# A change to a kernel

A Trainium2 kernel in raw Bass. Each change is traced through the code before it is run; then its result is given, and at the end why.

## The inputs

The reference program's inputs, by name, type and shape:

~~~text
L0_attn_x: float32 [2, 2048, 256]
L0_attn_f_in_w: float32 [1160, 256]
L0_attn_f_conv_w: float32 [640, 4]
L0_attn_f_conv_b: float32 [640]
L0_attn_f_dt_bias: float32 [8]
L0_attn_f_A_log: float32 [8]
L0_attn_f_Dp: float32 [8]
L0_attn_f_norm_w: float32 [512]
L0_attn_f_out_w: float32 [256, 512]
L0_attn_b_in_w: float32 [1160, 256]
L0_attn_b_conv_w: float32 [640, 4]
L0_attn_b_conv_b: float32 [640]
L0_attn_b_dt_bias: float32 [8]
L0_attn_b_A_log: float32 [8]
L0_attn_b_Dp: float32 [8]
L0_attn_b_norm_w: float32 [512]
L0_attn_b_out_w: float32 [256, 512]
L0_ffn_q_w: float32 [256, 256]
L0_ffn_k_w: float32 [256, 256]
L0_ffn_v_w: float32 [256, 256]
L0_ffn_out_w: float32 [256, 256]
L0_ffn_gate_w: float32 [256, 256]
L0_ffn_gate_b: float32 [256]
L0_ffn_scale_w: float32 [16, 16]
L0_ffn_n1_g: float32 [256]
L0_ffn_n1_b: float32 [256]
L0_ffn_n2_g: float32 [256]
L0_ffn_n2_b: float32 [256]
L0_ffn_moe_gate_w: float32 [256, 8]
L0_ffn_moe_gate_b: float32 [8]
L0_ffn_w1: float32 [8, 256, 512]
L0_ffn_b1: float32 [8, 512]
L0_ffn_ln_g: float32 [8, 512]
L0_ffn_ln_b: float32 [8, 512]
L0_ffn_w2: float32 [8, 512, 256]
L0_ffn_b2: float32 [8, 256]
L0_ffn_res_scale: float32 [8]
~~~

## The kernel

This version passes the check below. Parts that the changes do not touch are left out, as marked.

~~~python
from contextlib import ExitStack
import concourse.bass as bass
from concourse import mybir
from concourse.alu_op_type import AluOpType as ALU
F32 = mybir.dt.float32
BF16 = mybir.dt.bfloat16
U32 = mybir.dt.uint32
ACT = mybir.ActivationFunctionType
AX_X = mybir.AxisListType.X
P = 128
BATCH, SEQ, D = 2, 2048, 256
TOK = BATCH * SEQ
NCH = TOK // P
KD = D // P
BLK = 512
CPB = BLK // P
NBLK = TOK // BLK
BPS = SEQ // BLK
DI, NST, NH, HP = 512, 64, 8, 64
CI = DI // P
CX = (DI + 2 * NST) // P
TAPS = 4
EPS = 1e-5
AH, HD = 16, 16
NE, FF = 8, 512
FT = FF // P
class Signal:
    def __init__(self, sem, events, by):
        self.sem, self.events, self.by, self.raised = sem, list(events), by, 0
        self.value = {e: by * (i + 1) for i, e in enumerate(self.events)}
    def up(self, *event):
        e = event[0] if len(event) == 1 else event
        assert self.events[self.raised] == e, (self.events[self.raised], e)
        self.raised += 1
        return self.sem, self.by
    def at(self, *event):
        return self.sem, self.value[event[0] if len(event) == 1 else event]
    def all(self):
        return self.at(*self.events[-1]) if isinstance(self.events[-1], tuple) else self.at(self.events[-1])
# ... lines 40 to 42 left out
    def up(self):
        self.n += 1
        return self.sem, 1
    def last(self, back=0):
        return self.sem, self.n - back
class Sems:
    def __init__(self, nc):
        self.nc, self.raised = nc, []
    def engine(self, name):
        self.raised.append(self.nc.alloc_semaphore(name))
        return self.raised[-1]
    def events(self, name, events):
        return Signal(self.engine(name), events, 1)
    def own(self, name):
        return Own(self.engine(name))
    def dma(self, name, events):
        return Signal(self.nc.alloc_semaphore(name), events, 16)
# ... lines 60 to 63 left out
def heads(ap, n, w):
    return ap.rearrange("p (h q) -> p h q", h=n, q=w)
def over_last(ap, w):
    return ap.unsqueeze(2).to_broadcast([ap.shape[0], ap.shape[1], w])
def over_mid(ap, n):
    return ap.unsqueeze(1).to_broadcast([ap.shape[0], n, ap.shape[1]])
# ... lines 70 to 88 left out
def norm_and_steps(nc, sems, ctx, K, io, xnT, sp, cum_dram, w_in, chan, loaded):
    def sb(name, shape, dt=F32):
        return ctx.enter_context(nc.sbuf_tensor(name, shape, dt))
    def ps(name, shape, dt=F32):
        return ctx.enter_context(nc.psum_tensor(name, shape, dt))
# ... lines 94 to 106 left out
    cum = sp["cum"]
# ... lines 108 to 111 left out
    flip = ps("flip_psum", [P, NCH * NH])
    cump = ps("cum_psum", [P, 2, NCH * NH])
# ... lines 114 to 117 left out
    order = list(lagged((("stats", 0), ("turn", 1), ("steps", 2)), NBLK))
    turns = [(b, k) for b in range(NBLK) for k in range(KD)]
    x_load = [sems.dma(f"x_load{b}", [0]) for b in range(NBLK)]
    const_load = sems.dma("const_load", [0])
# ... lines 122 to 130 left out
    own = sems.own("stage1_vector")
    with nc.Block() as block:
        @block.sync
        def _(sp_):
            for b in range(NBLK):
                c = slice(b * CPB, (b + 1) * CPB)
                nc.sync.dma_start(x[:, c, :], xv[:, c, :]).then_inc(*x_load[b].up(0))
            for d in range(2):
                nc.sync.dma_start(chan[d][:, :], io[f"chan{d}"]).then_inc(*loaded["chan"].up(d))
            nc.sync.dma_start(w_in[:, :, :], io["w_in0"]).then_inc(*loaded["w_in"].up(0))
            sp_.wait_ge(*dve_steps.at("cum_t"))
            nc.sync.dma_start(cum_dram.rearrange("(a p) t -> p a t", p=P),
# ... lines 143 to 149 stand in the diff
            for b, k in turns:
                act.wait_ge(*turned.at(b, k))
                nc.scalar.copy(xnT[:, k, b * BLK:(b + 1) * BLK], tbank[(b * KD + k) % 3][:, :]).then_inc(*x_t.up(b, k))
            act.wait_ge(*dve_steps.at("softplus_in"))
            nc.scalar.activation(tmp[:, :, :], tmp[:, :, :], ACT.Exp).then_inc(*act_steps.up("exp"))
# ... lines 155 to 189 left out
            nc.tensor.matmul(flip[:, :], K["flip"], tmp[:, 1, :], start=True, stop=True).then_inc(*pe_steps.up("flip"))
            pe.wait_ge(*dve_steps.at("da"))
            nc.tensor.matmul(flat(cump), K["upto"], flat(da), start=True, stop=True).then_inc(*pe_steps.up("cum"))
            nc.tensor.matmul(flat(totp), K["ones"], flat(da), start=True, stop=True).then_inc(*pe_steps.up("tot"))
# ... lines 194 to 196 left out
                    t = nc.tensor.transpose(cum_t[:, d, k, :], cum[:, d, k * P:(k + 1) * P], K["ident"])
            t.then_inc(*pe_steps.up("cum_t"))
        @block.vector
        def _(ve):
# ... lines 201 to 219 left out
            bias = [dt_bias[:, d * NH:(d + 1) * NH].unsqueeze(1).to_broadcast([P, NCH, NH]) for d in range(2)]
# ... lines 221 to 236 left out
            nc.vector.scalar_tensor_tensor(sp["dt"][:, :, :], raw[:, :, :], 0.0, lg[:, :, :],
                                           ALU.max, ALU.add).then_inc(*own.up())
            ve.wait_ge(*own.last())
            for d in range(2):
                v = nc.vector.tensor_tensor(g3(da, d), g3(sp["dt"], d),
                                            neg_a[:, d * NH:(d + 1) * NH].unsqueeze(1).to_broadcast([P, NCH, NH]),
                                            ALU.mult)
# ... lines 244 to 250 stand in the diff
                                    ALU.subtract).then_inc(*dve_steps.up("rest"))
            ve.wait_ge(*pe_steps.at("cum_t"))
            nc.vector.tensor_copy(cumT[:, :, :, :], cum_t[:, :, :, :]).then_inc(*dve_steps.up("cum_t"))
        @block.gpsimd
        def _(po):
# ... lines 256 to 258 left out
BLOCKS = [(d, b, j) for d in range(2) for b in range(BATCH) for j in range(BPS)]
NB = len(BLOCKS)
NQ = NB * CPB
TILES_AT = [4, 0, 5], [1, 2, 6], [3, 7], [8]
def mamba_order():
# ... lines 264 to 266 left out
    for q in range(NQ):
        n, j = divmod(q, CPB)
        last, more, follows = j == CPB - 1, n + 1 < NB, q + 1 < NQ
# ... lines 270 to 288 left out
        if follows and last:
            yield "products", n + 1, q + 1
    yield "project_out", NB - 1, NQ - 1
def starts(q):
    return q % CPB == 0 and BLOCKS[q // CPB][2] == 0
def block_at(n):
    d, b, j = BLOCKS[n]
    return b * BPS + (j if d == 0 else BPS - 1 - j)
# ... lines 297 to 302 stand in the diff
    return slice(a + width - 1, a - 1 if a else None, -1)
def mamba(nc, sems, ctx, K, io, to_dram, cum_dram, xnT, sp, w_in, chan, loaded, acc):
    def sb(name, shape, dt=F32):
        return ctx.enter_context(nc.sbuf_tensor(name, shape, dt))
    def ps(name, shape, dt=F32):
        return ctx.enter_context(nc.psum_tensor(name, shape, dt))
    w_out = [sb(f"w_out{d}", [P, CI, D]) for d in range(2)]
    pre = sb("conv_in", [P, CX, TAPS - 1 + BLK])
    xs = sb("x_conv", [P, 2, CI, BLK])
    bc = sb("bc_conv", [P, BLK])
# ... lines 313 to 325 stand in the diff
    ce = sb("c_decayed", [P, 2, BLK])
    S = sb("state", [P, 2, DI // 2])
    ms = sb("mean_square", [P, 2])
    rrms = sb("rrms", [P, 2])
    rot = [ps(f"rot{i}", [P, BLK]) for i in range(3)]
    gb = ps("gb_psum", [P, BLK])
    xt = ps("xt_psum", [P, BLK])
    up = ps("state_psum", [P, BLK])
    yp = [ps(f"y_psum{i}", [P, BLK]) for i in range(2)]
# ... lines 335 to 341 stand in the diff
    chunks = lambda what: [q for _, q in of(what)]
    tiles = of("project")
    users = []
    for what, n, x in order:
# ... lines 346 to 352 stand in the diff
    def scan_of(what, d, q):
# ... lines 354 to 367 stand in the diff
    c_spread = sems.events("c_decay_ready", [q for q in chunks("decays_to") if not starts(q)])
    m_exp = sems.events("decay_ready", chunks("decays"))
    bc_ready = sems.events("bc_ready", [n for n, _ in of("silu_x")])
    x_ready = sems.events("x_ready", [n for n, _ in of("silu_x")])
    z_ready = sems.events("z_ready", [n for n, _ in of("silu_z")])
    acc_act = sems.events("rows_stored", [q for q in range(NQ) if BLOCKS[q // CPB][0] == 0])
    scaled = sems.events("w_out_scaled", range(2))
    conv = sems.events("convolved", [(n, c) for n, c in tiles if c < CX])
    halo = sems.events("halo_ready", [(0, c) for c in range(CX)] + [(n + 1, c) for n, c in tiles
                                                                         if c < CX and n + 1 < NB])
    z_dve = sems.events("z_stored_vector", [(n, c) for n, c in tiles if c == CX + CI - 1])
    x_dt = sems.events("x_dt_ready", chunks("products"))
# ... lines 380 to 404 stand in the diff
            for d in range(2):
                nc.sync.dma_start(w_out[d][:, :, :], io[f"w_out{d}"]).then_inc(*w_out_load[d].up(0))
            sp_.wait_ge(*loaded["zeros"].at(0))
            for k in range(KD):
                nc.sync.dma_start(to_dram.rearrange("(t p) (k c) -> p t k c", p=P, k=KD)[:, :, k, :],
                                  over_mid(K["zeros"], TILES)).then_inc(*loaded["zero_rows"].up(k))
# ... lines 411 to 425 stand in the diff
                d, sl, ch = BLOCKS[n][0], n % 2, slice(x % CPB * P, (x % CPB + 1) * P)
                q, two = x, x % 2
                if what == "project":
# ... lines 429 to 439 stand in the diff
                                             stop=(k == KD - 1))
                    m.then_inc(*projected.up(n, c))
                if what == "products":
# ... lines 443 to 449 stand in the diff
                    for c in range(CI):
                        t = nc.tensor.transpose(xt[:, c * P:(c + 1) * P], xs[:, sl, c, ch], K["ident"])
                    t.then_inc(*products_x.up(q))
# ... lines 453 to 459 stand in the diff
                                             xdt[:, two, h * HP:(h + 1) * HP], M[:, two, h * P:(h + 1) * P],
                                             start=(h < 2), stop=starts(q), skip_group_check=True)
                    if not starts(q):
                        pe.wait_ge(*c_ready.at(q))
                        pe.wait_ge(*s_ready.at(q - 1))
                        for h in range(NH):
                            o, j = halves[h % 2], h // 2
                            m = nc.tensor.matmul(yp[two][o, j * P:(j + 1) * P], S[o, 1 - two, j * HP:(j + 1) * HP],
                                                 ce[o, two, j * P:(j + 1) * P], start=False, stop=True,
                                                 skip_group_check=True)
                    m.then_inc(*y_summed.up(q))
                    pe.wait_ge(*b_ready.at(q))
                    pe.wait_ge(*x_w.at(q))
                    for r in range(2):
                        m = nc.tensor.matmul(up[halves[r], 0:DI // 2], btok[:, two, :],
                                             xw[:, two, :].rearrange("p (j r c) -> p j r c", r=2, c=HP)[:, :, r, :],
                                             start=True, stop=True, skip_group_check=True)
# ... lines 477 to 491 stand in the diff
            for what, n, x in order:
                d, sl, q, two = BLOCKS[n][0], n % 2, x, x % 2
# ... lines 494 to 507 stand in the diff
                    if n >= 2 and x == CX:
                        act.wait_ge(*gated.at((n - 1) * CPB - 1))
                    nc.scalar.copy(zs[:, sl, x - CX, :], bank["tile", n, x][:, :]).then_inc(*z_act.up(n, x))
                if what == "silu_x":
                    act.wait_ge(*conv.at(n, CI))
# ... lines 513 to 517 left out
                    nc.scalar.activation(CT[0:NST, sl, :], bc[NST:P, :], ACT.Silu)
                    nc.scalar.activation(CT[NST:P, sl, :], bc[NST:P, :], ACT.Silu).then_inc(*bc_ready.up(n))
                    act.wait_ge(*conv.at(n, CI - 1))
                    nc.scalar.activation(xs[:, sl, :, :], xs[:, sl, :, :], ACT.Silu).then_inc(*x_ready.up(n))
                if what == "silu_z":
# ... lines 523 to 544 stand in the diff
                    nc.scalar.mul(acc[:, chunk_at(q), :], bank["rows", q][:, 0:D],
                                  rrms[:, two:two + 1]).then_inc(*acc_act.up(q))
# ... lines 547 to 552 stand in the diff
                    v = nc.vector.tensor_scalar_mul(w_out[d][:, c, :], w_out[d][:, c, :], nw(d, c))
                v.then_inc(*scaled.up(d))
            for c in range(CX):
                nc.vector.memset(pre[:, c, 0:TAPS - 1], 0.0).then_inc(*halo.up(0, c))
            for what, n, x in order:
                d, sl, ch = BLOCKS[n][0], n % 2, slice(x % CPB * P, (x % CPB + 1) * P)
# ... lines 559 to 572 stand in the diff
                            h = nc.vector.tensor_copy(pre[:, c, 0:TAPS - 1], pre[:, c, BLK:])
                        else:
                            h = nc.vector.memset(pre[:, c, 0:TAPS - 1], 0.0)
                        h.then_inc(*halo.up(n + 1, c))
                if what == "project" and x == CX + CI - 1:
# ... lines 578 to 588 stand in the diff
                        ve.wait_ge(*x_w.at(q - 2))
# ... lines 590 to 603 stand in the diff
                        v = nc.vector.tensor_copy(S[:, two, :], up[:, 0:DI // 2])
                    else:
                        ve.wait_ge(*s_decayed.at(q))
# ... lines 607 to 628 stand in the diff
                        ve.wait_ge(*rooted.at(q))
                        g = chunk_at(q)
                        nc.vector.scalar_tensor_tensor(acc[:, g, :], bank["rows", q][:, 0:D], rrms[:, two:two + 1],
                                                       acc[:, g, :], ALU.mult, ALU.add).then_inc(*acc_dve.up(q))
        @block.gpsimd
        def _(po):
            for what, n, x in order:
                d, sl, ch = BLOCKS[n][0], n % 2, slice(x % CPB * P, (x % CPB + 1) * P)
                q, two = x, x % 2
                if what == "products":
# ... lines 639 to 641 left out
                    nc.gpsimd.tensor_tensor(heads(xw[:, two, :], NH, HP), heads(xdt[:, two, :], NH, HP),
                                            over_last(scan_of("eto", d, q), HP), ALU.mult).then_inc(*x_w.up(q))
                    if not starts(q):
                        po.wait_ge(*c_spread.at(q))
# ... lines 646 to 657 stand in the diff
                        po.wait_ge(*y_summed.at(q - 1))
                        nc.gpsimd.tensor_tensor(heads(S[:, two, :], NH // 2, HP), heads(S[:, 1 - two, :], NH // 2, HP),
                                                over_last(scan_of("etot", d, q), HP),
# ... lines 661 to 667 stand in the diff
                    nc.gpsimd.tensor_tensor(sq[:, two, 0:2, :], sq[:, two, 0:2, :], sq[:, two, 2:4, :],
                                            ALU.add).then_inc(*pool_own.up())
                    po.wait_ge(*pool_own.last())
                    nc.gpsimd.tensor_tensor(sq[:, two, 0, :], sq[:, two, 0, :], sq[:, two, 1, :],
                                            ALU.add).then_inc(*squared.up(q))
                if what == "project_out":
                    po.wait_ge(*mean_read.at(q))
# ... lines 675 to 684 left out
HG = 4
# ... lines 686 to 689 left out
GROUPS = [(b, g) for b in range(BATCH) for g in range(NG)]
# ... lines 691 to 694 left out
class Stacks:
    def __init__(self, nc, sems, scope, srcT):
        def sb(name, shape, dt=F32):
            return scope.enter_context(nc.sbuf_tensor(name, shape, dt))[:]
# ... lines 699 to 706 left out
        self.ones = sb("ones_row", [MROWS, P], BF16)
        self.qk_dram = nc.dram_tensor("qk_rows", (2, P, 3, SEQ), BF16, kind="Internal").ap()
        blocks = [(n, s) for n in range(len(GROUPS)) for s in range(SB)]
        halves = [(n, j) for n in range(len(GROUPS)) for j in range(2)]
        self.loaded = sems.dma("w_qk_load", range(2))
        self.one = sems.events("ones_row_ready", [0])
        self.ones_in = sems.dma("ones_fill", [0])
        self.projected = sems.events("qk_projected", blocks)
# ... lines 715 to 749 left out
        for s, x, _, q in S.blocks(j):
# ... lines 751 to 767 left out
        for s, x, p, _ in S.blocks(j):
# ... lines 769 to 772 left out
        for s, x, p, _ in S.blocks(j):
# ... lines 774 to 784 left out
    (_, x0, _, q0), (_, x1, _, q1) = S.blocks(j)
# ... lines 786 to 795 left out
        for s, x, p, _ in S.blocks(j):
# ... lines 797 to 799 left out
        for s, x, p, _ in S.blocks(j):
# ... lines 801 to 804 left out
    for s, _, p, q in S.blocks(j):
# ... lines 806 to 809 left out
        for kind, row, of in (("q", 0, q), ("k", w, k)):
            nc.sync.dma_start(S.qk_dram[n % 2, row:row + w, :, s * BLK:(s + 1) * BLK],
                              p[of, :, :]).then_inc(*S.saved[s].up(n, kind))
def stack_on_sync(nc, sp_, S, n, t, scored):
# ... lines 814 to 819 left out
    for kind, dst, base, part in (("q", S.qs, 0, Q_TERMS[t]), ("k", S.ks, HG * HD, K_TERMS[t])):
        rows = S.qk_dram[slot, base:base + HG * HD, part, :].rearrange("(h r) c -> r h c", h=HG)
        nc.sync.dma_start(dst[t * HD:(t + 1) * HD, slot, :, :], rows).then_inc(*S.stacked[slot].up(n, t, kind))
def residual_and_values(nc, sems, ctx, K, io, mixed, srcT, S, V, src_mv, src_rstd, x1_dram, x1_saved):
    def sb(name, shape, dt=F32):
        return ctx.enter_context(nc.sbuf_tensor(name, shape, dt))
    def ps(name, shape, dt=F32):
        return ctx.enter_context(nc.psum_tensor(name, shape, dt))
# ... lines 828 to 841 left out
    order = []
# ... lines 843 to 852 left out
    users = [(what, n, j, i) for what, n, j, i in order if what in ("project", "scale")]
    bank = {u: sbank[i % 2] for i, u in enumerate(users)}
    before = {u: users[i - 2] for i, u in enumerate(users) if i >= 2}
    def bank_read(u):
        what, n, j, i = u
        return S.raw_in.at(n, 2 * j + i) if what == "project" else S.ez_in.at(n, j)
# ... lines 859 to 872 left out
    own = sems.own("stage3_vector")
# ... lines 874 to 1038 left out
def attention(nc, sems, ctx, K, S, V, attn):
    def sb(name, shape, dt=F32):
        return ctx.enter_context(nc.sbuf_tensor(name, shape, dt))
    def ps(name, shape, dt=F32):
        return ctx.enter_context(nc.psum_tensor(name, shape, dt))
# ... lines 1044 to 1054 left out
    order = list(attention_order())
    splits = ("project", "scale")
    users = [step for step in order if step[0] in ("max", "turn_rows", "turn_out", *splits)]
    bank = {u: rbank[i % 3] for i, u in enumerate(users)}
    before = {u: users[i - 3] for i, u in enumerate(users) if i >= 3}
# ... lines 1060 to 1078 left out
    def bank_read(step):
        what, n, j, i = step
        if what == "max":
            return maxed.at(n, j, i)
        if what == "turn_rows":
            return rows_stored.at(n)
        if what == "turn_out":
            return divided.at(n)
        return S.raw_in.at(n, 2 * j + i) if what == "project" else S.ez_in.at(n, j)
# ... lines 1088 to 1158 left out
                        t = nc.tensor.transpose(bank[step][:, c * P:(c + 1) * P], pvs[:, c * P:(c + 1) * P], K["ident"])
# ... lines 1160 to 1245 left out
    def sb(name, shape, dt=F32):
        return ctx.enter_context(nc.sbuf_tensor(name, shape, dt))
# ... lines 1248 to 1252 left out
    gb = sb("gate_b", [P, KD])
# ... lines 1254 to 1280 left out
    order = list(lagged((("load", 0), ("turn", 0), ("source", 1), ("gate", 1), ("project", 2), ("norm", 3),
                         ("route", 5), ("turn_xr", 4)), NBLK))
    halves = [(b, i) for b in range(NBLK) for i in range(2)]
# ... lines 1284 to 1291 left out
    gated = sems.events("gated", halves)
# ... lines 1293 to 1305 left out
    own = sems.own("stage5_vector")
# ... lines 1307 to 1404 left out
            nc.tensor.matmul(ranks[:, 0, :, :].rearrange("p g e -> p (g e)"), K["before"], hf, start=True, stop=True,
                             skip_group_check=True)
            nc.tensor.matmul(ranks[:, 1, :, :].rearrange("p g e -> p (g e)"), K["ones"], hf, start=True, stop=True,
                             skip_group_check=True).then_inc(*pe_rank.up(0))
# ... lines 1409 to 1530 left out
def experts(nc, sems, ctx, K, io, tile_w, tile_b, to_dram, from_dram, scattered, saved):
    def sb(name, shape, dt=F32):
        return ctx.enter_context(nc.sbuf_tensor(name, shape, dt))
    def ps(name, shape, dt=F32):
        return ctx.enter_context(nc.psum_tensor(name, shape, dt))
    W = sb("expert_w", [P, RING, WROW])
# ... lines 1537 to 1550 left out
    order = [("fetch", i) for i in range(RING - 2)]
# ... lines 1552 to 1571 left out
    own = sems.own("stage6_vector")
    with nc.Block() as block:
# ... lines 1574 to 1610 left out
                        t = nc.tensor.transpose(tb[two][:, k * P:(k + 1) * P], xg[:, s, k * P:(k + 1) * P], K["ident"])
# ... lines 1612 to 1625 left out
                        t = nc.tensor.transpose(gp[two][:, c * P:(c + 1) * P], hb[:, two, c * P:(c + 1) * P], K["ident"])
# ... lines 1627 to 1637 left out
        def _(act):
            for what, i in order:
# ... lines 1640 to 1645 left out
                if what == "second":
# ... lines 1647 to 1651 left out
                    for c in range(FT):
                        e = nc.scalar.activation(gT[:, two, c, :], gp[two][:, c * P:(c + 1) * P], ACT.Gelu,
                                                 scale=W[:, s, o + c:o + c + 1],
                                                 bias=W[:, s, o + FT + c:o + FT + c + 1])
# ... lines 1656 to 1685 left out
def finish_tokens(nc, sems, ctx, K, io, xr, wsum, pos, from_dram, x1_dram, out, saved):
    def sb(name, shape, dt=F32):
        return ctx.enter_context(nc.sbuf_tensor(name, shape, dt))
# ... lines 1689 to 1696 left out
    order = list(lagged((("weigh", 0), ("center", 1), ("norm2", 2), ("norm2_stats", 3), ("last", 4), ("residual", 5)),
                        NBLK))
# ... lines 1699 to 1710 left out
    own = sems.own("stage7_vector")
    with nc.Block() as block:
# ... lines 1713 to 1723 left out
        def _(po):
# ... lines 1725 to 1730 left out
            for what, b in order:
# ... lines 1732 to 1735 left out
                if what == "norm2":
                    rows = sel[:, b * CPB:(b + 1) * CPB, :]
# ... lines 1738 to 1740 left out
        def _(ve):
            for what, b in order:
                rows = sel[:, b * CPB:(b + 1) * CPB, :]
# ... lines 1744 to 1774 left out
        def _(act):
            nc.scalar.dma_start(rowsv[:, :, :], io["n2"]).then_inc(*n2_load.up(0))
            for what, b in order:
                if what in ("center", "last"):
                    i = norm_of[what]
                    act.wait_ge(*shifted[i].at(b))
                    for c in range(CPB):
                        row = sel[:, b * CPB + c, :]
# ... lines 1783 to 1794 stand in the diff
    i = np.arange(P)
    t["ident"][i, i] = 1
    t["flip"][i, P - 1 - i] = 1
    t["upto"][:] = i[:, None] <= i[None, :]
# ... lines 1799 to 1804 stand in the diff
        sems = Sems(nc)
        x1_dram = nc.dram_tensor("x1_scratch", (P, NCH, D), F32, kind="Internal").ap()
        to_dram = nc.dram_tensor("expert_rows", (TILES * P, D), F32, kind="Internal").ap()
        cum_dram = nc.dram_tensor("cum_rows", (2 * NCH * NH, P), F32, kind="Internal").ap()
        from_dram = nc.dram_tensor("expert_results", (TILES * P, D), F32, kind="Internal").ap()
        def sb(scope, name, shape, dt=F32):
            return scope.enter_context(nc.sbuf_tensor(name, shape, dt))
        main = sb(ctx, "tokens", [P, NCH, D])
# ... lines 1813 to 1833 stand in the diff
                norm_and_steps(nc, sems, stage, K, io, turned, sp, cum_dram, w_in, chan, loaded)
            with ExitStack() as stage:
                mamba(nc, sems, stage, K, io, to_dram, cum_dram, turned, sp, w_in, chan, loaded, main)
        sems.clear()
# ... lines 1838 to 1856 left out
def layout(a):
# ... lines 1858 to 1861 left out
    def rows(v):
# ... lines 1863 to 1897 left out
def kernel(**inputs):
# ... lines 1899 to 1902 left out
    io = {n: nc.dram_tensor("in_" + n, v.shape, mybir.dt.from_np(v.dtype), kind="ExternalInput").ap()
# ... lines 1904 to 1908 left out
~~~

## The check

Each version is built for the chip and then run in the instruction-level simulator with its race detector on. The run must end, and the outputs must be finite and agree with the reference within bounds. A version can fail by a data race, a semaphore race, a deadlock, NaN or inf, wrong values, a read of memory that it has not written, or a refusal by the build. The simulator fills memory that was never written with NaN and refuses most reads of bytes that still belong to an earlier tile.

## Change 1, to the kernel above

~~~diff
--- before.py
+++ after.py
@@ -143,7 +143,8 @@
                               cumT[:, :, :, :].rearrange("p d k t -> p (d k) t")).then_inc(*loaded["cum_rows"].up(0))
         @block.scalar
         def _(act):
-            nc.scalar.dma_start(K["all"], io["consts"]).then_inc(*const_load.up(0))
+            nc.scalar.dma_start(K["all"], io["consts"][:, 0:C_KEPT]).then_inc(*const_load.up(0))
+            nc.scalar.dma_start(K["mask"], io["consts"][:, C_KEPT:]).then_inc(*loaded["mask"].up(0))
             nc.scalar.dma_start(wdt[:, :, :], io["w_dt"]).then_inc(*dt_load.up(0))
             nc.scalar.dma_start(dt_bias[:, :], io["dt_bias"]).then_inc(*dt_load.up(1))
             nc.scalar.dma_start(a_log[:, :], io["a_log"]).then_inc(*dt_load.up(2))
@@ -244,7 +245,6 @@
             v.then_inc(*dve_steps.up("da"))
             ve.wait_ge(*pe_steps.at("cum"))
             nc.vector.tensor_copy(cum[:, :, :], cump[:, :, :]).then_inc(*dve_steps.up("cum"))
-            nc.vector.tensor_scalar_mul(sp["ncum"][:, :, :], cump[:, :, :], -1.0)
             ve.wait_ge(*dve_steps.at("cum"))
             ve.wait_ge(*pe_steps.at("tot"))
             nc.vector.tensor_tensor(rest[:, :, :], totp[:, :, :], cum[:, :, :],
@@ -297,6 +297,8 @@
 def chunk_at(q):
     n, j = divmod(q, CPB)
     return block_at(n) * CPB + (j if BLOCKS[n][0] == 0 else CPB - 1 - j)
+def column(c):
+    return DI + c * P if c < CX else (c - CX) * P
 def span(a, width, backward):
     if not backward:
         return slice(a, a + width)
@@ -313,13 +315,12 @@
     BT = sb("b_t", [NST, 2, BLK])
     CT = sb("c_t", [P, 2, BLK])
     zs = sb("z_gate", [P, 2, CI, BLK])
-    xd = sb("x_skip", [P, 2, CI, P])
-    ypre = sb("y_pre", [P, 2, CI, P])
+    xd = sb("x_skip", [P, 2, CI, BLK])
     yg = sb("y_gated", [P, 2, CI, P])
     sq = sb("y_squares", [P, 2, CI, P])
-    cum = sb("cum_rows_in", [P, 3, NH * P])
+    cum = sb("cum_rows_in", [P, 2, NH * P])
     M = sb("decay", [P, 2, NH * P])
-    gm = sb("cb_masked", [P, 2, P])
+    cum2 = sb("cum_pairs_in", [P, 2, BLK])
     btok = sb("b_tok", [P, 2, NST])
     xdt = sb("x_dt", [P, 2, DI])
     xw = sb("x_w", [P, 2, DI])
@@ -335,7 +336,7 @@
     tap = lambda d, c, i: chan[d][:, c * TAPS + i:c * TAPS + i + 1]
     cbias = lambda d, c: chan[d][:, CX * TAPS + c:CX * TAPS + c + 1]
     o1 = CX * (TAPS + 1)
-    dp = lambda d: chan[d][:, o1:o1 + CI]
+    dp = lambda d, c: chan[d][:, o1 + c:o1 + c + 1]
     nw = lambda d, c: chan[d][:, o1 + CI + c:o1 + CI + c + 1]
     order = list(mamba_order())
     of = lambda *names: [(n, x) for what, n, x in order if what in names]
@@ -346,7 +347,7 @@
         if what == "project":
             users.append(("tile", n, x))
         if what == "project_out":
-            users += [("mean", x), ("rows", x)]
+            users.append(("rows", x))
     bank = {u: rot[i % 3] for i, u in enumerate(users)}
     before = {u: users[i - 3] for i, u in enumerate(users) if i >= 3}
     halves = [slice(r * NST, (r + 1) * NST) for r in range(2)]
@@ -354,14 +355,13 @@
         g, n = chunk_at(q), NH // 2 if what == "etot" else NH
         return sp[what][:, d, g * n:(g + 1) * n]
     w_out_load = [sems.dma(f"w_out_load{d}", [0]) for d in range(2)]
-    w_in_load = sems.dma("w_in_load1", [0])
+    w_in_load = [sems.dma(f"w_in_load1_{j}", tiles) for j, tiles in enumerate(TILES_AT)]
     projected = sems.events("projected", tiles)
-    cum_load = [sems.dma(f"cum_rows_load{i}", range(i, NQ, 3)) for i in range(3)]
+    cum_load = [sems.dma(f"cum_rows_load{i}", range(i, NQ, 2)) for i in range(2)]
     products_g = sems.events("products_cb", chunks("products"))
     products_x = sems.events("x_turned_chunk", chunks("products"))
     y_summed = sems.events("y_summed", chunks("across"))
     s_summed = sems.events("state_summed", chunks("across"))
-    mean_summed = sems.events("mean_summed", chunks("project_out"))
     rows_out = sems.events("rows_projected", chunks("project_out"))
     conv_in = sems.events("conv_in_stored", [(n, c) for n, c in tiles if c < CX])
     z_act = sems.events("z_stored_scalar", [(n, c) for n, c in tiles if CX <= c < CX + CI - 1])
@@ -380,25 +380,25 @@
     m_ready = sems.events("m_ready", chunks("products"))
     b_ready = sems.events("b_tok_ready", chunks("products"))
     s_ready = sems.events("state_ready", chunks("across"))
-    y_read = sems.events("y_read", chunks("across"))
     gated = sems.events("y_gated_ready", chunks("across"))
     mean_read = sems.events("mean_read", chunks("project_out"))
     acc_dve = sems.events("rows_added", [q for q in range(NQ) if BLOCKS[q // CPB][0] == 1])
     clamped = sems.events("decays_clamped", chunks("decays_to"))
-    skip = sems.events("x_skip_ready", chunks("products"))
+    skip = sems.events("x_skip_ready", [n for n, _ in of("silu_z")])
+    y_skip = sems.events("y_skip_added", chunks("across"))
+    pair_load = [sems.dma(f"cum_pairs_load{i}", [(q, r) for q in range(i, NQ, 2) if not starts(q) for r in range(2)]) for i in range(2)]
     x_w = sems.events("x_w_ready", chunks("products"))
     c_ready = sems.events("c_decayed_ready", [q for q in chunks("products") if not starts(q)])
     s_decayed = sems.events("state_decayed", [q for q in chunks("across") if not starts(q)])
     squared = sems.events("squares_ready", chunks("across"))
     rooted = sems.events("rrms_ready", chunks("project_out"))
     own = sems.own("mamba_vector")
+    act_own = sems.own("mamba_scalar")
     pool_own = sems.own("mamba_pool")
     def bank_read(user):
-        if user[0] == "mean":
-            return mean_read.at(user[1])
         if user[0] == "rows":
             return (acc_act if BLOCKS[user[1] // CPB][0] == 0 else acc_dve).at(user[1])
-        return (conv_in if user[2] < CX else z_act if user[2] < CX + CI - 1 else z_dve).at(*user[1:])
+        return (conv if user[2] < CX else z_act if user[2] < CX + CI - 1 else z_dve).at(*user[1:])
     with nc.Block() as block:
         @block.sync
         def _(sp_):
@@ -411,15 +411,23 @@
             sp_.wait_ge(*loaded["cum_rows"].at(0))
             for q in range(NQ):
                 g = (BLOCKS[q // CPB][0] * NCH + chunk_at(q)) * NH
-                if q >= 3:
-                    sp_.wait_ge(*clamped.at(q - 3))
-                    if not starts(q - 3):
-                        sp_.wait_ge(*c_spread.at(q - 3))
-                if q == NQ // 2:
-                    sp_.wait_ge(*projected.at(NB // 2 - 1, TILES_AT[-1][-1]))
-                    nc.sync.dma_start(w_in[:, :, :], io["w_in1"]).then_inc(*w_in_load.up(0))
-                nc.sync.dma_start(cum[:, q % 3, :], cum_dram[g:g + NH, :].rearrange("h t -> (h t)").unsqueeze(0)
-                                  .to_broadcast([P, NH * P])).then_inc(*cum_load[q % 3].up(q))
+                if q >= 2:
+                    sp_.wait_ge(*clamped.at(q - 2))
+                j = q - (NQ // 2 - CPB - 1)
+                if 0 <= j < CPB:
+                    sp_.wait_ge(*projected.at(NB // 2 - 1, TILES_AT[j][-1]))
+                    for c in TILES_AT[j]:
+                        at = slice(column(c), column(c) + P)
+                        nc.sync.dma_start(w_in[:, :, at], io["w_in1"][:, :, at]).then_inc(*w_in_load[j].up(c))
+                nc.sync.dma_start(cum[:, q % 2, :], cum_dram[g:g + NH, :].rearrange("h t -> (h t)").unsqueeze(0)
+                                  .to_broadcast([P, NH * P])).then_inc(*cum_load[q % 2].up(q))
+                if q >= 2 and not starts(q) and not starts(q - 2):
+                    sp_.wait_ge(*c_spread.at(q - 2))
+                for r in range(0 if starts(q) else 2):
+                    rows = cum_dram[g:g + NH, :].rearrange("(j r) t -> r j t", r=2)[r]
+                    nc.sync.dma_start(heads(cum2[halves[r], q % 2, :], NH // 2, P),
+                                      rows.unsqueeze(0).to_broadcast([NST, NH // 2, P])
+                                      ).then_inc(*pair_load[q % 2].up(q, r))
         @block.tensor
         def _(pe):
             for what, n, x in order:
@@ -429,11 +437,12 @@
                     c, user = x, ("tile", n, x)
                     if (n, c) == tiles[0]:
                         pe.wait_ge(*loaded["w_in"].at(0))
-                    if n == NB // 2 and c == TILES_AT[0][0]:
-                        pe.wait_ge(*w_in_load.at(0))
+                    if n == NB // 2:
+                        for load in (load for load, tiles in zip(w_in_load, TILES_AT) if tiles[0] == c):
+                            pe.wait_ge(*load.all())
                     if user in before:
                         pe.wait_ge(*bank_read(before[user]))
-                    col = DI + c * P if c < CX else (c - CX) * P
+                    col = column(c)
                     for k in range(KD):
                         m = nc.tensor.matmul(bank[user][:, :], w_in[:, k, col:col + P],
                                              xnT[:, k, span(block_at(n) * BLK, BLK, d)], start=(k == 0),
@@ -443,7 +452,7 @@
                     if q % CPB == 0:
                         pe.wait_ge(*x_ready.at(n))
                     if q:
-                        pe.wait_ge(*b_ready.at(q - 1))
+                        pe.wait_ge(*m_ready.at(q - 1))
                     nc.tensor.matmul(gb[:, 0:P], BT[:, sl, ch], CT[0:NST, sl, ch], start=True, stop=True)
                     nc.tensor.transpose(gb[:, P:P + NST], BT[:, sl, ch],
                                         K["ident"][0:NST, 0:NST]).then_inc(*products_g.up(q))
@@ -453,7 +462,7 @@
                 if what == "across":
                     pe.wait_ge(*m_ready.at(q))
                     if q >= 2:
-                        pe.wait_ge(*y_read.at(q - 2))
+                        pe.wait_ge(*gated.at(q - 2))
                     for h in range(NH):
                         o = HP * (h % 2)
                         m = nc.tensor.matmul(yp[two][o:o + HP, (h // 2) * P:(h // 2 + 1) * P],
@@ -477,15 +486,14 @@
                     m.then_inc(*s_summed.up(q))
                 if what == "project_out":
                     pe.wait_ge(*squared.at(q))
-                    pe.wait_ge(*bank_read(before["mean", q]))
-                    nc.tensor.matmul(bank["mean", q][:, 0:1], sq[:, two, 0, :], K["over_di"], start=True,
-                                     stop=True).then_inc(*mean_summed.up(q))
+                    pe.wait_ge(*bank_read(before["rows", q]))
+                    nc.tensor.matmul(bank["rows", q][:, D:D + 1], sq[:, two, 0, :], K["over_di"], start=True,
+                                     stop=True, skip_group_check=True)
                     if q % (NQ // 2) == 0:
                         pe.wait_ge(*scaled.at(d))
-                    pe.wait_ge(*bank_read(before["rows", q]))
                     for c in range(CI):
                         m = nc.tensor.matmul(bank["rows", q][:, 0:D], yg[:, two, c, :], w_out[d][:, c, :],
-                                             start=(c == 0), stop=(c == CI - 1))
+                                             start=False, stop=(c == CI - 1), skip_group_check=True)
                     m.then_inc(*rows_out.up(q))
         @block.scalar
         def _(act):
@@ -494,14 +502,10 @@
                 if what == "project" and x < CX:
                     act.wait_ge(*projected.at(n, x))
                     act.wait_ge(*halo.at(n, x))
-                    nc.scalar.copy(pre[:, x, TAPS - 1:], bank["tile", n, x][:, :])
-                    if x == CI and n >= 1:
-                        act.wait_ge(*bc_ready.at(n - 1))
-                    if x == 0 and n >= 2:
-                        act.wait_ge(*products_x.at((n - 1) * CPB - 1))
-                        act.wait_ge(*skip.at((n - 1) * CPB - 1))
-                    out = xs[:, sl, x, :] if x < CI else bc[:, :]
-                    nc.scalar.activation(out, bank["tile", n, x][:, :], ACT.Identity, bias=cbias(d, x),
+                    t = bank["tile", n, x]
+                    nc.scalar.copy(pre[:, x, TAPS - 1:], t[:, :]).then_inc(*act_own.up())
+                    act.wait_ge(*act_own.last())
+                    nc.scalar.activation(t[:, :], t[:, :], ACT.Identity, bias=cbias(d, x),
                                          scale=tap(d, x, TAPS - 1)).then_inc(*conv_in.up(n, x))
                 if what == "project" and CX <= x < CX + CI - 1:
                     act.wait_ge(*projected.at(n, x))
@@ -523,22 +527,20 @@
                     act.wait_ge(*z_act.at(n, CX + CI - 2))
                     act.wait_ge(*z_dve.at(n, CX + CI - 1))
                     nc.scalar.activation(zs[:, sl, :, :], zs[:, sl, :, :], ACT.Silu).then_inc(*z_ready.up(n))
+                    act.wait_ge(*x_ready.at(n))
+                    if n >= 2:
+                        act.wait_ge(*y_skip.at((n - 1) * CPB - 1))
+                    for c in range(CI):
+                        e = nc.scalar.mul(xd[:, sl, c, :], xs[:, sl, c, :], dp(d, c))
+                    e.then_inc(*skip.up(n))
                 if what == "decays_to" and not starts(q):
-                    act.wait_ge(*cum_load[q % 3].at(q))
+                    act.wait_ge(*pair_load[q % 2].at(q, 1))
                     if q >= 2:
                         act.wait_ge(*y_summed.at(q - 2))
-                    for r in range(2):
-                        e = nc.scalar.activation(heads(ce[halves[r], two, :], NH // 2, P),
-                                                 cum[halves[r], q % 3, :].rearrange("p (j r t) -> p j r t", r=2, t=P)
-                                                 [:, :, r, :], ACT.Exp)
-                    e.then_inc(*c_spread.up(q))
+                    nc.scalar.activation(ce[:, two, :], cum2[:, q % 2, :], ACT.Exp).then_inc(*c_spread.up(q))
                 if what == "decays":
                     act.wait_ge(*clamped.at(q))
-                    for h in range(NH):
-                        t = slice(h * P, (h + 1) * P)
-                        e = nc.scalar.activation(M[:, two, t], M[:, two, t], ACT.Exp,
-                                                 bias=scan_of("ncum", d, q)[:, h:h + 1])
-                    e.then_inc(*m_exp.up(q))
+                    nc.scalar.activation(M[:, two, :], M[:, two, :], ACT.Exp).then_inc(*m_exp.up(q))
                 if what == "project_out" and d == 0:
                     act.wait_ge(*rows_out.at(q))
                     act.wait_ge(*rooted.at(q))
@@ -547,6 +549,7 @@
         @block.vector
         def _(ve):
             ve.wait_ge(*loaded["chan"].all())
+            ve.wait_ge(*loaded["mask"].at(0))
             for d in range(2):
                 ve.wait_ge(*w_out_load[d].at(0))
                 for c in range(CI):
@@ -559,14 +562,20 @@
                 q, two = x, x % 2
                 if what == "project" and x < CX:
                     c = x
+                    t = bank["tile", n, c]
                     out = xs[:, sl, c, :] if c < CI else bc[:, :]
                     ve.wait_ge(*conv_in.at(n, c))
-                    for t in range(TAPS - 2, -1, -1):
-                        if t < TAPS - 2:
-                            ve.wait_ge(*own.last())
-                        v = nc.vector.scalar_tensor_tensor(out, pre[:, c, t:t + BLK], tap(d, c, t), out, ALU.mult,
-                                                           ALU.add)
-                        v.then_inc(*(own.up() if t else conv.up(n, c)))
+                    for i in range(TAPS - 2, 0, -1):
+                        nc.vector.scalar_tensor_tensor(t[:, :], pre[:, c, i:i + BLK], tap(d, c, i), t[:, :], ALU.mult,
+                                                       ALU.add).then_inc(*own.up())
+                        ve.wait_ge(*own.last())
+                    if c == CI and n >= 1:
+                        ve.wait_ge(*bc_ready.at(n - 1))
+                    if c == 0 and n >= 2:
+                        ve.wait_ge(*products_x.at((n - 1) * CPB - 1))
+                        ve.wait_ge(*skip.at(n - 2))
+                    nc.vector.scalar_tensor_tensor(out, pre[:, c, 0:BLK], tap(d, c, 0), t[:, :], ALU.mult,
+                                                   ALU.add).then_inc(*conv.up(n, c))
                     if n + 1 < NB:
                         ve.wait_ge(*conv.at(n, c))
                         if BLOCKS[n + 1][2]:
@@ -578,11 +587,15 @@
                     ve.wait_ge(*projected.at(n, x))
                     nc.vector.tensor_copy(zs[:, sl, x - CX, :], bank["tile", n, x][:, :]).then_inc(*z_dve.up(n, x))
                 if what == "decays_to":
-                    ve.wait_ge(*cum_load[q % 3].at(q))
+                    ve.wait_ge(*cum_load[q % 2].at(q))
                     if q >= 2:
                         ve.wait_ge(*y_summed.at(q - 2))
-                    nc.vector.tensor_tensor(heads(M[:, two, :], NH, P), heads(cum[:, q % 3, :], NH, P),
-                                            over_last(scan_of("cum", d, q), P), ALU.min).then_inc(*clamped.up(q))
+                    for h in range(NH):
+                        t = slice(h * P, (h + 1) * P)
+                        v = nc.vector.scalar_tensor_tensor(M[:, two, t], cum[:, q % 2, t],
+                                                           scan_of("cum", d, q)[:, h:h + 1], K["mask"], ALU.subtract,
+                                                           ALU.min)
+                    v.then_inc(*clamped.up(q))
                 if what == "products":
                     ve.wait_ge(*products_x.at(q))
                     if q >= 2:
@@ -590,14 +603,12 @@
                         ve.wait_ge(*y_summed.at(q - 2))
                     nc.vector.tensor_tensor(heads(xdt[:, two, :], NH, HP), heads(xt[:, :], NH, HP),
                                             over_last(scan_of("dt", d, q), HP), ALU.mult).then_inc(*x_dt.up(q))
-                    nc.vector.tensor_tensor(gm[:, two, :], gb[:, 0:P], K["upto"], ALU.mult).then_inc(*own.up())
                     if q >= 2:
                         ve.wait_ge(*s_summed.at(q - 2))
                     nc.vector.tensor_copy(btok[:, two, :], gb[:, P:P + NST]).then_inc(*b_ready.up(q))
                     ve.wait_ge(*m_exp.at(q))
-                    ve.wait_ge(*own.last())
                     mm = heads(M[:, two, :], NH, P)
-                    nc.vector.tensor_tensor(mm, mm, over_mid(gm[:, two, :], NH), ALU.mult).then_inc(*m_ready.up(q))
+                    nc.vector.tensor_tensor(mm, mm, over_mid(gb[:, 0:P], NH), ALU.mult).then_inc(*m_ready.up(q))
                 if what == "across":
                     ve.wait_ge(*s_summed.at(q))
                     if starts(q):
@@ -607,22 +618,23 @@
                         v = nc.vector.tensor_tensor(S[:, two, :], up[:, 0:DI // 2], S[:, two, :], ALU.add)
                     v.then_inc(*s_ready.up(q))
                     ve.wait_ge(*y_summed.at(q))
-                    ve.wait_ge(*skip.at(q))
-                    nc.vector.tensor_tensor(ypre[:, two, :, :], heads(yp[two][:, :], CI, P), xd[:, two, :, :],
-                                            ALU.add).then_inc(*y_read.up(q))
+                    if q % CPB == 0:
+                        ve.wait_ge(*skip.at(n))
+                    y = heads(yp[two][:, :], CI, P)
+                    nc.vector.tensor_tensor(y, y, xd[:, sl, :, ch], ALU.add).then_inc(*y_skip.up(q))
                     if q % CPB == 0:
                         ve.wait_ge(*z_ready.at(n))
                     if q >= 2:
                         ve.wait_ge(*rows_out.at(q - 2))
                         ve.wait_ge(*squared.at(q - 2))
-                    ve.wait_ge(*y_read.at(q))
-                    nc.vector.tensor_tensor(yg[:, two, :, :], ypre[:, two, :, span(0, P, d)],
+                    ve.wait_ge(*y_skip.at(q))
+                    nc.vector.tensor_tensor(yg[:, two, :, :], y[:, :, span(0, P, d)],
                                             zs[:, sl, :, span(q % CPB * P, P, d)], ALU.mult).then_inc(*gated.up(q))
                 if what == "project_out":
-                    ve.wait_ge(*mean_summed.at(q))
+                    ve.wait_ge(*rows_out.at(q))
                     if q >= 2:
                         ve.wait_ge(*rooted.at(q - 2))
-                    nc.vector.tensor_scalar_add(ms[:, two:two + 1], bank["mean", q][:, 0:1],
+                    nc.vector.tensor_scalar_add(ms[:, two:two + 1], bank["rows", q][:, D:D + 1],
                                                 EPS).then_inc(*mean_read.up(q))
                     if d == 1:
                         ve.wait_ge(*rows_out.at(q))
@@ -646,12 +658,6 @@
                         ceh = heads(ce[:, two, :], NH // 2, P)
                         nc.gpsimd.tensor_tensor(ceh, ceh, over_mid(CT[:, sl, ch], NH // 2),
                                                 ALU.mult).then_inc(*c_ready.up(q))
-                    if q >= 2:
-                        po.wait_ge(*y_read.at(q - 2))
-                    if q % CPB == 0:
-                        po.wait_ge(*x_ready.at(n))
-                    nc.gpsimd.tensor_tensor(xd[:, two, :, :], xs[:, sl, :, ch], over_last(dp(d), P),
-                                            ALU.mult).then_inc(*skip.up(q))
                 if what == "across":
                     if not starts(q):
                         po.wait_ge(*s_ready.at(q - 1))
@@ -661,7 +667,7 @@
                                                 ALU.mult).then_inc(*s_decayed.up(q))
                     po.wait_ge(*gated.at(q))
                     if q >= 2:
-                        po.wait_ge(*mean_summed.at(q - 2))
+                        po.wait_ge(*rows_out.at(q - 2))
                     nc.gpsimd.tensor_tensor(sq[:, two, :, :], yg[:, two, :, :], yg[:, two, :, :],
                                             ALU.mult).then_inc(*pool_own.up())
                     po.wait_ge(*pool_own.last())
@@ -1783,12 +1789,13 @@
                         v = nc.scalar.activation(row, row, ACT.Identity, bias=shift[:, b % 2, i, c:c + 1],
                                                  scale=rstd[:, b % 2, i, c:c + 1])
                     v.then_inc(*normed[i].up(b))
-C_PARTS = [("ident", P), ("flip", P), ("upto", P), ("ones", P), ("before", P), ("over_di", 1)]
+C_PARTS = [("ident", P), ("flip", P), ("upto", P), ("ones", P), ("before", P), ("over_di", 1), ("mask", P)]
 C_AT, _at = {}, 0
 for _n, _w in C_PARTS:
     C_AT[_n] = (_at, _w)
     _at += _w
 C_WIDTH = _at
+C_KEPT = C_AT["mask"][0]
 def constants():
     import numpy as np
     t = {n: np.zeros((P, w), np.float32) for n, w in C_PARTS}
@@ -1799,6 +1806,7 @@
     t["ones"][:] = 1
     t["before"][:] = i[:, None] < i[None, :]
     t["over_di"][:] = 1.0 / DI
+    t["mask"][:] = np.where(i[:, None] <= i[None, :], 0.0, -1e30)
     return np.concatenate([t[n] for n, _ in C_PARTS], axis=1)
 def build(nc, io, out):
     with ExitStack() as ctx:
@@ -1813,21 +1821,22 @@
         turned = sb(ctx, "tokens_t", [P, KD, TOK])
         src_mv = sb(ctx, "src_mv", [P, NCH, 2])
         src_rstd = sb(ctx, "src_rstd", [P, NCH])
-        cf = sb(ctx, "const_f32", [P, C_WIDTH])
-        K = {n: cf[:, C_AT[n][0]:C_AT[n][0] + C_AT[n][1]] for n, _ in C_PARTS}
+        cf = sb(ctx, "const_f32", [P, C_KEPT])
+        K = {n: cf[:, C_AT[n][0]:C_AT[n][0] + C_AT[n][1]] for n, _ in C_PARTS if n != "mask"}
         K["all"] = cf[:, :]
         K["identb"] = sb(ctx, "const_ident_bf16", [P, P], BF16)[:, :]
         K["power"] = sb(ctx, "minus_half", [P, 1])[:, :]
         K["zeros"] = sb(ctx, "zeros", [P, P])[:, :]
         loaded = {"chan": sems.dma("chan_load", range(2)), "w_in": sems.dma("w_in_load0", [0]),
                   "zeros": sems.events("zeros_ready", [0]), "zero_rows": sems.dma("zero_rows", range(KD)),
-                  "cum_rows": sems.dma("cum_rows_save", [0])}
+                  "cum_rows": sems.dma("cum_rows_save", [0]), "mask": sems.dma("mask_load", [0])}
         x1_saved = sems.dma("x1_save", range(NBLK))
         scattered = sems.dma("scatter", range(NCH))
         saved = [sems.dma(f"expert_save{i}", range(i, TILES, 2)) for i in range(2)]
         with ExitStack() as scan:
-            sp = {n: sb(scan, "scan_" + n, [P, 2, NCH * NH]) for n in ("dt", "eto", "cum", "ncum")}
+            sp = {n: sb(scan, "scan_" + n, [P, 2, NCH * NH]) for n in ("dt", "eto", "cum")}
             sp["etot"] = sb(scan, "scan_etot", [P, 2, NCH * NH // 2])
+            K["mask"] = sb(scan, "causal_mask", [P, P])[:, :]
             w_in = sb(scan, "w_in", [P, KD, 2 * DI + 2 * NST])
             chan = [sb(scan, f"chan{d}", [P, CX * (TAPS + 1) + 2 * CI]) for d in range(2)]
             with ExitStack() as stage:
~~~

### Trace

**Step 1. The hunks.**
- Stage 1, scalar queue: `consts` arrives by two DMAs, into `K["all"]` and `K["mask"]`, the second counted on `loaded["mask"]`. `sp["ncum"]` goes.
- `column(c)` replaces the inline column formula.
- Buffers: `xd` becomes [P,2,CI,512]; `ypre`, `gm` go; `cum` has 2 slots; `cum2` [P,2,512] is new.
- The "mean" bank user goes; column D of the rows bank holds the mean.
- `w_in_load` becomes four semaphores; `pair_load`, `y_skip`, `act_own` are new; `skip` is keyed by block.
- Sync: split reload of `w_in`, two-slot `cum`, pair loads.
- PE: waits on `m_ready(q-1)`, `gated(q-2)`; mean and rows share a bank.
- Scalar and vector: convolution accumulates in the PSUM tile; the mask moves before the Exp; the skip is added inside `yp`.
- Pool: skip product removed; the wait on `mean_summed` becomes one on `rows_out`.

**Step 2. Mask and constants.** `C_PARTS` before `mask` is 5*128+1 = 641 columns, so `C_KEPT` = 641 and `cf` keeps its size. `K["mask"]` is created in scope `scan` before `norm_and_steps`; its DMA fills [128,128]; vector does `ve.wait_ge(*loaded["mask"].at(0))` before any use. The only printed reader of `ncum` is removed.

**Step 3. Space.** Bytes per partition:
- tokens and tokens_t 65536; src 384; const 2564; ident, power, zeros 772: 69256.
- scan: 3*2048 + 1024 + 512 + 9216 + 264 = 17160, giving 86416.
- mamba: w_out 8192, pre 10300, xs 16384, bc 2048, BT and CT 8192, zs 16384, xd 16384, yg and sq 8192, cum 8192, M 8192, cum2 4096, btok 512, xdt and xw 8192, ce 4096, S 2048, ms and rrms 16: 121420.

The total is 207836. The Trainium skill's SBUF page gives about 208 KiB (212992) usable. About 5 KiB remains, more than padding these few tensors costs. It fits.

**Step 4. Decay.** `(cum_t - cum_i) min mask`, with mask 0 for i<=t, else -1e30. Operands are SBUF tensors plus a [P,1] scalar. Exp of -1e30 gives 0, and the allowed entries match the old clamp and bias. Then `mm * over_mid(gb[:, 0:P])` has one PSUM input. Is `gb` still held when PE rewrites it? PE now waits on `m_ready.at(q - 1)`, the last vector reader, which follows the `btok` copy in the vector queue. The `own.last()` wait that went guarded `gm` only. A cycle would need decays(q-1) behind products(q) in scalar's order; vector consumes `m_exp(q-1)` in products(q-1), as before.

**Step 5. `cum` and `cum2` slots.** NQ = 64; starts at 0, 16, 32, 48. q=2: wait clamped(0), load slot 0, then pair slot 0 for the first time. q=3: clamped(1), c_spread(1). The odd case is q=18: starts(16), so no c_spread wait is made. Is slot 0, last read at q=14, free? At q=17 sync waited on `c_spread.at(15)`, which counts past 14. Free. `pair_load` takes two DMAs of 16 each; the reader waits on `(q, 1)`, the full total, and the next pair on that semaphore comes only after `c_spread`. Shapes: source [64,4,128], destination [64,4,128], with j and r laid as the old rearrange did.

**Step 6. The `w_in` reload.** j = q-27, so q = 27..30. q=27 waits projected(7,5), then loads columns of 4, 0, 5; q=30 waits projected(7,8). PE projects in order 4,0,5,1,2,6,3,7,8, so each group's old columns are finished. At n=8 PE waits `load.all()` at c = 4, 1, 3, 8: values 48, 48, 32, 16. `all()` handles integer events. Does sync block a `cum` that PE needs first? The order generator is partly left out; by `TILES_AT`, block 7's group j appears to belong to chunk 24+j, three chunks before the matching load. No cycle appears in the printed lines.

**Step 7. Convolution in PSUM.** Scalar copies `t` to `pre`, waits `act_own`, scales `t` in place, raises `conv_in`. Vector runs i=2, then 1, each with `own` and a wait, then tap 0 into `xs` or `bc`. Each instruction has one PSUM input and fp32 output. PE reuses the bank after `conv.at`, the final reader. Rewriting `xs` at c=0 waits products_x((n-1)*4-1) and skip(n-2), and c=0 precedes 1, 2, 3; `bc` waits bc_ready(n-1).

**Step 8. What went with the moved waits.** Scalar formerly waited on Pool's `skip`, which also followed Pool's reads of `CT`. Does silu_x(n) now overwrite `CT` too early? Scalar still passes `act.wait_ge(*gated.at((n - 1) * CPB - 1))` at x == CX, the third tile. `gated` follows y_summed, for which PE waited on `c_ready`; it also follows products of that chunk. Provided silu_x(n) comes after tile 5, as its need of conv(n,3) suggests, it closes.

**Step 9. Skip in place.** `xd` slot n%2 is rewritten after y_skip((n-1)*4-1), its last reader. Vector waits skip(n) at the block's first chunk. `y` is added in place in PSUM, `y_skip` is waited on, then read into `yg`, reversed for d=1; PE rewrites `yp[two]` only after gated(q-2). Scalar waits x_ready(n) inside silu_z(n): a self-wait if silu_x came later. Those yields are left out; the last x tile (3) precedes the last z tile (8).

**Step 10. Mean beside rows.** The mean matmul writes column 256 with `start=True`, all four quadrants. By the Trainium skill's PSUM page this clears the bits of the whole bank, so c=0 with `start=False` overwrites columns 0..255, and c=1..3 add; column 256 is untouched. Vector reads it after `rows_out`. For d=0, does scalar collide in that bank? It waits `rooted`, and Pool's project_out begins with `mean_read`. PE's reuse waits on `acc_act`, behind that chain, or on `acc_dve`, later on vector's own queue. Pool rewrites `sq` after rows_out(q-2), which covers the mean matmul.

**Step 11. Removed names.** The diff drops the printed uses of `y_read`, `mean_summed` and `ypre`. Pool's `x_ready` wait guarded its own read of `xs`, which went as well. Semaphores grow by five; the total is not printed.

**Step 12. Weighing.** No fault stands. The riskiest access is the `CT` rewrite, closed by the `gated.at((n - 1) * CPB - 1)` wait; next is the shared rows bank, closed by `start=True` on the mean. The residue is the unprinted order of silu_x and silu_z. The forecast is a pass.

Verdict before the run: it passes the check (chance of passing: 83 in 100).

### Result

The version passed the check. It also gave the right result on a Trainium2 chip.

## Why change 1 passed

A near version failed with a data race:

~~~text
RaceCondition: Single-core race (core 0)
WRITE(cum_pairs_in) without proper synchronization with prior op WRITE(cum_pairs_in) that updates cum_pairs_load0 to 16, but this WRITE only waited on cum_pairs_load0 >= 0. Both are SDMA packets (numbered per (queue, engine) ring, over the whole run, in the order their producers registered them): prior is packets on HWDGE queue of SP (qSPDynamicHW) engines 0,1,2,3,4,5,6,7,8,9,10,11,12,13,14,15 (#17 on engine 0); current is packets on HWDGE queue of SP (qSPDynamicHW) engines 0,1,2,3,4,5,6,7,8,9,10,11,12,13,14,15 (#23 on engine 0): same ring (engine 0), but no packet from #17 up to (not includin [cut]
[cut]
~~~

From that version to this one (the hunks that bear on the fault; 3 others are left out):

~~~diff
--- before.py
+++ after.py
@@ -385,5 +387,5 @@
     skip = sems.events("x_skip_ready", [n for n, _ in of("silu_z")])
     y_skip = sems.events("y_skip_added", chunks("across"))
-    pair_load = [sems.dma(f"cum_pairs_load{i}", [(q, r) for q in range(i, NQ, 2) for r in range(2)]) for i in range(2)]
+    pair_load = [sems.dma(f"cum_pairs_load{i}", [(q, r) for q in range(i, NQ, 2) if not starts(q) for r in range(2)]) for i in range(2)]
     x_w = sems.events("x_w_ready", chunks("products"))
     c_ready = sems.events("c_decayed_ready", [q for q in chunks("products") if not starts(q)])
@@ -412,12 +414,15 @@
                 if q >= 2:
                     sp_.wait_ge(*clamped.at(q - 2))
-                if q == NQ // 2:
-                    sp_.wait_ge(*projected.at(NB // 2 - 1, TILES_AT[-1][-1]))
-                    nc.sync.dma_start(w_in[:, :, :], io["w_in1"]).then_inc(*w_in_load.up(0))
+                j = q - (NQ // 2 - CPB - 1)
+                if 0 <= j < CPB:
+                    sp_.wait_ge(*projected.at(NB // 2 - 1, TILES_AT[j][-1]))
+                    for c in TILES_AT[j]:
+                        at = slice(column(c), column(c) + P)
+                        nc.sync.dma_start(w_in[:, :, at], io["w_in1"][:, :, at]).then_inc(*w_in_load[j].up(c))
                 nc.sync.dma_start(cum[:, q % 2, :], cum_dram[g:g + NH, :].rearrange("h t -> (h t)").unsqueeze(0)
                                   .to_broadcast([P, NH * P])).then_inc(*cum_load[q % 2].up(q))
-                if q >= 2 and not starts(q - 2):
+                if q >= 2 and not starts(q) and not starts(q - 2):
                     sp_.wait_ge(*c_spread.at(q - 2))
-                for r in range(2):
+                for r in range(0 if starts(q) else 2):
                     rows = cum_dram[g:g + NH, :].rearrange("(j r) t -> r j t", r=2)[r]
                     nc.sync.dma_start(heads(cum2[halves[r], q % 2, :], NH // 2, P),
~~~

The place most easily broken is `cum2`, whose two slots are refilled by DMA. Its only reader, the Exp in `decays_to`, runs under `not starts(q)`, and `c_spread` has no event for a start chunk.

The near version loaded pairs for every q with `for r in range(2)`. At q=0 it filled slot 0, and nobody waited for that load before the refill at q=2. At q=2, `not starts(q - 2)` is false, so sync made no wait on `c_spread`; `clamped(0)` covers only `cum`. The second write to slot 0 was therefore unordered with the first. The message matches: the prior write takes `cum_pairs_load0` to 16, which is q=0, r=0, and the current one, likely q=2, waited for 0. The same queue gives these two writes no order; the DMA page says so too.

Now `range(0 if starts(q) else 2)` issues nothing at 0, 16, 32 and 48, and the event list of `pair_load` drops the same chunks. q=2 is the first fill of slot 0. At q=18 the previous fill is q=14, and sync has already waited `c_spread.at(15)` at q=17. That value includes the Exp of q=14, which itself waited for `pair_load` (14, 1).

The trace in hindsight. The forecast was right. Step 5 decided it: it has q=2 load the pair slot "for the first time" and closes q=18 by `c_spread.at(15)`, the exact spot where the near version raced, though it does not quote `range(0 if starts(q) else 2)`.

The 207836 bytes, the loads at q = 27..30, the waits of 48, 48, 32, 16 and the growth of five semaphores all recount.

Step 12 ranked the `CT` rewrite and the rows bank above `cum2`; the near version broke at `cum2`. Steps 6, 8 and 9 leaned on the left-out order of `mamba_order`; the pass settles those doubts, the unprinted semaphore total of step 11 and the fit of step 3.

To carry over. When a DMA ring skips its slot-free wait for chunks that have no reader, check that it also issues no load for those chunks, and that the first load after a skipped one is ordered behind the slot's last real load.
